# A change to a kernel

A Trainium2 kernel in Tile. Each change is traced through the code before it is run; then its result is given, and at the end why.

## The inputs

The reference program's inputs, by name, type and shape:

~~~text
x: float32 [2, 96, 128, 128]
L0_conv_in_w: float32 [4, 384, 96]
L0_conv_conv_w: float32 [4, 192, 4]
L0_conv_conv_b: float32 [4, 192]
L0_conv_xproj_w: float32 [4, 38, 192]
L0_conv_dt_w: float32 [4, 192, 6]
L0_conv_dt_b: float32 [4, 192]
L0_conv_A_log: float32 [4, 192, 16]
L0_conv_Dp: float32 [4, 192]
L0_conv_outp_w: float32 [4, 96, 192]
L0_conv_fuse_w: float32 [96, 384]
L0_conv_fuse_b: float32 [96]
L0_ffn_W1: float32 [384, 96]
L0_ffn_b1: float32 [384]
L0_ffn_W2: float32 [96, 384]
L0_ffn_b2: float32 [96]
L1_conv_kernel: float32 [96, 96, 3, 3]
L1_ffn_W1: float32 [384, 96]
L1_ffn_b1: float32 [384]
L1_ffn_W2: float32 [96, 384]
L1_ffn_b2: float32 [96]
~~~

## The kernel

This version passes the check below.

~~~python
from contextlib import ExitStack
from functools import partial
import numpy as np
import concourse.bass as bass
import concourse.tile as tile
from concourse import mybir
from concourse._compat import with_exitstack
F32 = mybir.dt.float32
F16 = mybir.dt.float16
BF16 = mybir.dt.bfloat16
F8 = mybir.dt.float8e5
AF = mybir.ActivationFunctionType
ALU = mybir.AluOpType
PSUM = bass.MemoryType.PSUM
DRAM = bass.MemoryType.DRAM
NB = 2
C = 96
W = 128
L = W * W
T = 512
NT = L // T
R = T // W
S = 16
RK = 6
DI = 192
HID = 384
PAIRS = ((0, 2), (1, 3))
NG = 3
COPIES = 16
B_AHEAD = 3
C_AHEAD = 2
AHEAD = 2
BY_POOL = ()
BCO = 32
NBC = 4 * S
@with_exitstack
def tile_metaformer(ctx: ExitStack, tc: tile.TileContext, a: dict, out: bass.AP):
    nc = tc.nc
    cpool = ctx.enter_context(tc.tile_pool(name="const", bufs=1))
    accp = ctx.enter_context(tc.tile_pool(name="accp", bufs=1))
    dpool = ctx.enter_context(tc.tile_pool(name="dram", bufs=2, space=DRAM))
    def const(name, shape):
        t = cpool.tile(list(shape), F32, name=name)
        nc.sync.dma_start(t, a[name])
        return t
    mean_w = cpool.tile([C, C], F32, name="mean_w")
    nc.vector.memset(mean_w, 1.0 / C)
    eps_c = cpool.tile([128, 1], F32, name="eps_c")
    nc.vector.memset(eps_c, 1e-6)
    eps_t = cpool.tile([128, 1], F32, name="eps_t")
    nc.vector.memset(eps_t, 1e-5)
    minus_one = cpool.tile([128, 1], F32, name="minus_one")
    nc.vector.memset(minus_one, -1.0)
    ident = const("ident", (128, 128))
    center = cpool.tile([C, C], F32, name="center")
    nc.vector.tensor_scalar_add(center, ident[0:C, 0:C], -1.0 / C)
    inz = const("inz", (C, 4, DI))
    convb = const("convb", (128, 2, NG))
    bcw = const("bcw", (128, 2, NG, BCO + NBC))
    dtw = const("dtw", (2 * RK, 2, NG * 128))
    dtb = const("dtb", (128, 2, NG))
    fuseb = const("fuseb", (C, 1))
    amat = cpool.tile([128, 2, NG, S], F32, name="amat")
    dmat = cpool.tile([128, 2, NG, 128], F32, name="dmat")
    gmat = cpool.tile([128, 2, NG + 1, C], F32, name="gmat")
    inx = cpool.tile([C, 4, 4, DI], F32, name="inx")
    nc.vector.memset(gmat, 0.0)
    with tc.tile_pool(name="prep", bufs=1) as pp, tc.tile_pool(name="prep_ps", bufs=2, space=PSUM) as pps:
        alog = pp.tile([128, 2, NG, S], F32, name="alog")
        nc.sync.dma_start(alog, a["alog"])
        nc.scalar.activation(alog, alog, AF.Exp)
        nc.vector.tensor_scalar_mul(amat, alog, -1.0)
        dskip = pp.tile([128, 2, NG], F32, name="dskip")
        nc.sync.dma_start(dskip, a["dskip"])
        for pi in range(2):
            for g in range(NG):
                nc.vector.tensor_scalar_mul(dmat[:, pi, g, :], ident, dskip[:, pi, g : g + 1])
        inxw = pp.tile([C, 4, DI], F32, name="inxw")
        nc.sync.dma_start(inxw, a["inx"])
        taps = pp.tile([C, 4, 4, DI], F32, name="taps")
        nc.sync.dma_start(taps, a["taps"].broadcast_to((C, 4, 4, DI)))
        for d in range(4):
            nc.vector.tensor_tensor(inx[:, d], taps[:, d], inxw[:, d, None, :].broadcast_to((C, 4, DI)), ALU.mult)
        outw = pp.tile([C, 4, DI], F32, name="outw")
        nc.sync.dma_start(outw, a["outw"])
        fusew = pp.tile([C, 4, C], F32, name="fusew")
        nc.sync.dma_start(fusew, a["fusew"])
        for pi, (da, db) in enumerate(PAIRS):
            pieces = [
                (slice(0, 128), da, 0, 128),
                (slice(0, 64), da, 128, 192),
                (slice(64, 128), db, 0, 64),
                (slice(0, 128), db, 64, 192),
            ]
            for g, (rows, d, lo, hi) in enumerate(pieces):
                ps = pps.tile([128, C], F32, name="ps")
                nc.tensor.matmul(ps[rows, :], outw[:, d, lo:hi], fusew[:, d, :], start=True, stop=True)
                nc.vector.tensor_copy(gmat[rows, pi, g, :], ps[rows, :])
    def layernorm(x, eps, dst, wp, psp, bufs=2, **cast):
        xm = psp.tile([C, T], F32, name="xm", bufs=bufs)
        nc.tensor.matmul(xm, center, x, start=True, stop=True)
        yield
        sq = wp.tile([C, T], F32, name="sq")
        nc.scalar.activation(sq, xm, AF.Square)
        yield
        v = psp.tile([C, T], F32, name="v")
        nc.tensor.matmul(v, mean_w, sq, start=True, stop=True)
        yield
        rs = wp.tile([C, T], F32, name="rs")
        nc.scalar.activation(rs, v, AF.Ln, bias=eps)
        nc.scalar.activation(rs, rs, AF.Exp, scale=-0.5)
        yield
        if len(dst.shape) == 3:
            xm, rs = (t.rearrange("c (h w) -> c h w", w=W) for t in (xm, rs))
        nc.vector.tensor_tensor(dst, xm, rs, ALU.mult, **cast)
    def together(*streams):
        turn = 0
        streams, done = list(streams), object()
        while streams:
            left = []
            for at, g in streams:
                if turn < at or next(g, done) is not done:
                    left.append((at, g))
            streams = left
            turn += 1
    def in_order(st):
        et = mybir.EngineType
        st.enter_context(tc.manual_schedule(engines={et.Activation, et.DVE, et.Pool, et.PE, et.SP}))
    def normalize(b, acc, xnr, xnc):
        blk = 4 * T
        with ExitStack() as st:
            pool = lambda n, bufs, **kw: st.enter_context(tc.tile_pool(name=n, bufs=bufs, **kw))
            full, wp, psp = pool("n1", 1), pool("n2", 3), pool("n_ps", 3, space=PSUM)
            in_order(st)
            nc.scalar.preload_act_table_set("natural_log_exp_and_others")
            xn = full.tile([C, L], F32, name="xn")
            for j in range(L // blk):
                sl = bass.ts(j, blk)
                nc.sync.dma_start(acc[:, sl], a["x"][b, :, sl])
            def one(r):
                sl = bass.ts(r, T)
                yield from layernorm(acc[:, sl], eps_c[0:C, 0:1], xn[:, sl], wp, psp, 5)
                if (r + 1) % 4 == 0:
                    sl = bass.ts(r // 4, blk)
                    nc.sync.dma_start(xnr[:, sl], xn[:, sl])
            together(*((r, one(r)) for r in range(NT)))
            cols = xn.rearrange("c (h w) -> c w h", w=W)
            for j in range(L // blk):
                stg = wp.tile([C, blk], F32, name="stg")
                half = blk // W // 2
                for i, eng in enumerate((nc.gpsimd.tensor_copy, nc.scalar.copy)):
                    eng(
                        stg[:, i * half * W : (i + 1) * half * W].rearrange("c (w h) -> c w h", h=W),
                        cols[:, j * 2 * half + i * half : j * 2 * half + (i + 1) * half, :],
                    )
                nc.sync.dma_start(xnc[:, bass.ts(j, blk)], stg)
    def mamba(acc, xnr, xnc):
        with ExitStack() as st:
            pool = lambda n, bufs, **kw: st.enter_context(tc.tile_pool(name=n, bufs=bufs, **kw))
            io, one, two, gen = pool("io", 1), pool("one", 1), pool("two", 2), pool("gen", 4)
            ps_w, ps_y, ps_m = (pool(n, k, space=PSUM) for n, k in (("ps_w", 3), ("ps_y", 1), ("ps_m", 1)))
            rows_d = pool("rows_d", 3, space=DRAM)
            hst = one.tile([128, NG, S], F32, name="hst")
            enter = one.tile([128, NG, S], F32, name="enter")
            acc_w = acc.rearrange("c (h w) -> c w h", w=W)
            def misc():
                return ps_m.tile([128, T], F32, name="misc")
            def inproj(pi, g, w, src, taps):
                ps = misc()
                for k in taps:
                    se = {"start": k == taps[0], "stop": k == taps[-1]}
                    for d, rows, lo, hi in (
                        ((0, slice(0, 128), 0, 128),),
                        ((0, slice(0, 64), 128, 192), (1, slice(64, 128), 0, 64)),
                        ((1, slice(0, 128), 64, 192),),
                    )[g]:
                        nc.tensor.matmul(ps[rows, :], w(PAIRS[pi][d], k, lo, hi), src[d][:, k : k + T], **se)
                return ps
            def prologue(pi, i, d):
                rev = pi == 1
                lo = L - (i + 1) * T if rev else i * T
                src = []
                def load():
                    for n, dram in (("xa", xnr), ("xb", xnc)):
                        t = io.tile([C, T + 3], F32, name=n)
                        if i == 0:
                            nc.gpsimd.memset(t[:, T : T + 3] if rev else t[:, 0:3], 0.0)
                            nc.sync.dma_start(t[:, 0:T] if rev else t[:, 3 : T + 3], dram[:, lo : lo + T])
                        else:
                            nc.sync.dma_start(t, dram[:, lo : lo + T + 3] if rev else dram[:, lo - 3 : lo + T])
                        src.append(t[:, ::-1] if rev else t)
                    d["dt"], d["dtu"], d["yg"] = [], [], []
                def conv(g):
                    d["ps"] = inproj(pi, g, lambda dd, k, lo, hi: inx[:, dd, k, lo:hi], src, (0, 1, 2, 3))
                def conv_out(g):
                    if g == 0:
                        d["xc"] = two.tile([128, NG, T], F32, name="xc")
                    nc.scalar.activation(d["xc"][:, g, :], d["ps"], AF.Identity, bias=convb[:, pi, g : g + 1])
                def gate(g):
                    d["ps"] = inproj(pi, g, lambda dd, k, lo, hi: inz[:, dd, lo:hi], src, (3,))
                def gate_out(g):
                    if g == 0:
                        d["sz"] = two.tile([128, NG, T], F32, name="sz")
                    nc.scalar.copy(d["sz"][:, g, :], d["ps"])
                def silu(name):
                    nc.scalar.activation(d[name], d[name], AF.Silu)
                    nc.scalar.preload_act_table_set("natural_log_exp_and_others")
                def rows():
                    d["ps"] = misc()
                    for g in range(NG):
                        nc.tensor.matmul(
                            d["ps"][0 : BCO + NBC, :], bcw[:, pi, g, :], d["xc"][:, g, :], start=g == 0, stop=g == NG - 1
                        )
                def rows_out():
                    d["rows"] = one.tile([BCO + NBC, T], F32, name="rows")
                    nc.scalar.copy(d["rows"], d["ps"][0 : BCO + NBC, :])
                    d["bcd"] = rows_d.tile([2, 2 * COPIES, S + 1, T], F32, name="bcd")
                    for n in range(4):
                        to = d["bcd"][n // 2, n % 2 * COPIES : (n % 2 + 1) * COPIES, 0:S, :]
                        r = d["rows"][BCO + n * S : BCO + (n + 1) * S, None, :].broadcast_to((S, COPIES, T))
                        nc.sync.dma_start(to.rearrange("n s t -> s n t"), r)
                def dt_in(g):
                    d["ps"] = misc()
                    w = dtw[:, pi, g * 128 : (g + 1) * 128]
                    nc.tensor.matmul(d["ps"], w, d["rows"][0 : 2 * RK, :], start=True, stop=True)
                def dt_exp(g):
                    bias = dtb[:, pi, g : g + 1]
                    d["e"] = one.tile([128, T], F32, name="e")
                    nc.scalar.activation(d["e"], d["ps"], AF.Abs, bias=bias)
                    dt = gen.tile([128, T], F32, name="dt")
                    nc.scalar.activation(dt, d["ps"], AF.Relu, bias=bias)
                    nc.scalar.activation(d["e"], d["e"], AF.Exp, scale=-1.0)
                    d["dt"].append(dt)
                def dt_ln(g):
                    d["q"] = one.tile([128, T], F32, name="q")
                    nc.scalar.activation(d["q"], d["e"], AF.Identity, bias=1.0)
                    d["ln"] = one.tile([128, T], F32, name="ln")
                    nc.scalar.activation(d["ln"], d["q"], AF.Ln)
                    nc.scalar.activation(d["q"], d["q"], AF.Identity, bias=minus_one[:, 0:1])
                def dt_q(g):
                    nc.gpsimd.tensor_tensor(d["q"], d["e"], d["q"], ALU.subtract)
                def dt_log(g):
                    nc.gpsimd.tensor_tensor(d["ln"], d["ln"], d["q"], ALU.add)
                def dt_sum(g):
                    nc.gpsimd.tensor_tensor(d["dt"][g], d["dt"][g], d["ln"], ALU.add)
                def dt_u(g):
                    dtu = gen.tile([128, T], F32, name="dtu")
                    nc.gpsimd.tensor_tensor(dtu, d["dt"][g], d["xc"][:, g, :], ALU.mult)
                    d["dtu"].append(dtu)
                at = [(0, 0, load), (8, 1, partial(silu, "xc")), (14, 1, partial(silu, "sz"))]
                at += [(12, 0, rows), (12, 1, rows_out)]
                for g, k in enumerate((4, 5, 6)):
                    at += [(k, 0, partial(conv, g)), (k, 1, partial(conv_out, g))]
                for g, k in enumerate((7, 10, 11)):
                    at += [(k, 0, partial(gate, g)), (k, 1, partial(gate_out, g))]
                for g, k in enumerate((13, 18, 21)):
                    pieces = (0, 0, dt_in), (0, 1, dt_exp), (1, 1, dt_ln), (2, 0, dt_q), (3, 0, dt_log), (3, 0, dt_sum), (4, 0, dt_u)
                    at += [(k + m, where, partial(f, g)) for m, where, f in pieces]
                return sorted(at, key=lambda p: p[:2])
            def row_tile(d, g, s, k, ahead):
                t = gen.tile([128, 4, T], F32, name=f"row{k}", bufs=ahead + 1)
                src = d["bcd"][k, COPIES // 2 * g : COPIES // 2 * g + COPIES, None, s : s + 4, :]
                nc.sync.dma_start(t, src.broadcast_to((COPIES, 128 // COPIES, 4, T)))
                return t
            def entering(pi, d, g):
                nc.scalar.activation(enter[:, g, :], amat[:, pi, g, :], AF.Exp, scale=d["dt"][g][:, 0:1])
                nc.gpsimd.tensor_tensor(enter[:, g, :], enter[:, g, :], hst[:, g, :], ALU.mult)
            def b_part(i, d, g, s, b):
                nc.gpsimd.tensor_tensor(b, d["dtu"][g][:, None, :].broadcast_to((128, 2, T)), b, ALU.mult)
                if i > 0:
                    nc.gpsimd.tensor_tensor(b[:, :, 0], b[:, :, 0], enter[:, g, s : s + 2], ALU.add)
            def decay(pi, d, g, s):
                da = ps_w.tile([128, 2, T], F32, name="da")
                for j in range(2):
                    nc.scalar.activation(da[:, j, :], d["dt"][g], AF.Exp, scale=amat[:, pi, g, s + j : s + j + 1])
                return da
            def scan(j, da, b, h):
                nc.vector.tensor_tensor_scan(h[:, j, :], da[:, j, :], b[:, j, :], 0.0, ALU.mult, ALU.add)
            def sums(s, y, c):
                for j in range(2):
                    nc.tensor.matmul(y, ident, c[:, j, :], start=False, stop=s + j == S - 1)
            def by_pool(s, y, h, c):
                nc.gpsimd.tensor_tensor(c, h, c, ALU.mult)
                sums(s, y, c)
            def gated(pi, d, g, y):
                t = d["sz"][:, g, :]
                nc.vector.tensor_tensor(t, y, t, ALU.mult)
                d["yg"].append(t[:, ::-1] if pi == 1 else t)
            def project(pi, i, d, g):
                lo = L - (i + 1) * T if pi == 1 else i * T
                d["acc"] = acc[:, lo : lo + T] if g == 1 else acc_w[:, lo // W : lo // W + R, :]
                d["po"] = misc()[0:C, :]
                nc.tensor.matmul(d["po"], ident[0:C, 0:C], d["acc"], start=True, stop=False)
                for k in range(2):
                    nc.tensor.matmul(d["po"], gmat[:, pi, 2 * g - 2 + k, :], d["yg"][g - 1 + k], start=False, stop=k == 1)
            def collect(pi, d, g):
                if g == 1 and pi == 0:
                    nc.scalar.activation(d["acc"], d["po"], AF.Identity, bias=fuseb[:, 0:1])
                else:
                    nc.scalar.copy(d["acc"], d["po"] if g == 1 else d["po"].rearrange("c (w h) -> c w h", h=W))
            in_order(st)
            steps = [(pi, i) for pi in range(2) for i in range(NT)]
            units = [(g, s) for g in range(NG) for s in range(0, S, 2)]
            nu = len(units)
            total = nu * len(steps)
            state = [{} for _ in steps]
            todo = {}
            def later(k, where, f, *args):
                todo.setdefault((k, where), []).append(partial(f, *args))
            def issue(k, where):
                for f in todo.pop((k, where), ()):
                    f()
            for _, _, f in prologue(*steps[0], state[0]):
                f()
            bs, cs, das, hs = {}, {}, {}, {}
            def fetch(k, n, ahead, m):
                if k < total:
                    t = row_tile(state[k // nu], *units[k % nu], n, ahead)
                    m[k], m[k + 1] = t[:, 0:2, :], t[:, 2:4, :]
            def feed(k):
                if k < total:
                    n = k // nu
                    b_part(steps[n][1], state[n], *units[k % nu], bs[k])
            def feed_decay(k):
                if k < total:
                    n = k // nu
                    das[k] = decay(steps[n][0], state[n], *units[k % nu])
            ys = {}
            def behind(k):
                n, u = divmod(k, nu)
                (pi, i), d, (g, s) = steps[n], state[n], units[u]
                h, c = hs.pop(k), cs.pop(k)
                if (g, s) not in BY_POOL:
                    nc.vector.tensor_tensor(c, h, c, ALU.mult)
                nc.scalar.copy(hst[:, g, s : s + 2], h[:, :, T - 1])
                if s == 0:
                    if k > 0:
                        pn, pu = divmod(k - 1, nu)
                        gated(steps[pn][0], state[pn], units[pu][0], ys.pop(k - 1))
                    y = ps_y.tile([128, T], F32, name="y")
                    nc.tensor.matmul(y, dmat[:, pi, g, :], d["xc"][:, g, :], start=True, stop=False)
                else:
                    y = ys.pop(k - 1)
                ys[k] = y
                if (g, s) in BY_POOL:
                    later(k + 1, 1, by_pool, s, y, h, c)
                else:
                    sums(s, y, c)
                if k == total - 1:
                    gated(pi, d, g, y)
                if s == S - 2 and g > 0:
                    later(k + 4, 0, project, pi, i, d, g)
                    later(k + 4, 1, collect, pi, d, g)
            for m, (n, ahead) in ((bs, (0, B_AHEAD)), (cs, (1, C_AHEAD))):
                for k in range(ahead):
                    fetch(2 * k, n, ahead, m)
            for k in range(AHEAD):
                feed(k)
                feed_decay(k)
            for k in range(total + 6):
                n, u = divmod(k, nu)
                if u == 0 and n + 1 < len(steps):
                    for m, where, f in prologue(*steps[n + 1], state[n + 1]):
                        later(k + m, where, f)
                    if steps[n + 1][1] > 0:
                        for g in range(NG):
                            later(k + nu - 4 + nu // NG * g, 1, entering, steps[n + 1][0], state[n + 1], g)
                if k % 2 == 0:
                    fetch(k + 2 * B_AHEAD, 0, B_AHEAD, bs)
                feed(k + AHEAD)
                issue(k, 0)
                if k < total:
                    (g, s) = units[u]
                    da, b = das.pop(k), bs.pop(k)
                    hs[k] = b if (g, s) in BY_POOL else da
                    scan(0, da, b, hs[k])
                if 0 < k <= total:
                    behind(k - 1)
                if k < total:
                    scan(1, da, b, hs[k])
                if k % 2 == 0:
                    fetch(k + 2 * C_AHEAD, 1, C_AHEAD, cs)
                feed_decay(k + AHEAD)
                issue(k, 1)
    def ffn_and_conv(b, acc):
        with ExitStack() as st:
            pool = lambda n, bufs, **kw: st.enter_context(tc.tile_pool(name=n, bufs=bufs, **kw))
            one, wp = pool("f1", 1), pool("f2", 3)
            psp = pool("f_ps", 2, space=PSUM)
            in_order(st)
            kw = one.tile([C, 9, C], F32, name="kw")
            nc.sync.dma_start(kw, a["kw"])
            layers = []
            for n in range(2):
                w1f = one.tile([C, HID], F32, name=f"w1f{n}")
                nc.sync.dma_start(w1f, a[f"w1_{n}"])
                w1 = one.tile([C, HID], F8, name=f"w1{n}")
                nc.vector.tensor_copy(w1, w1f, saturate=False)
                w2f = one.tile([128, 3, C], F32, name=f"w2f{n}")
                nc.sync.dma_start(w2f, a[f"w2_{n}"])
                w2 = one.tile([128, 3, C], F8, name=f"w2{n}")
                nc.vector.tensor_copy(w2, w2f, saturate=False)
                bs = []
                for name, rows, cols in ((f"b1_{n}", 128, 3), (f"b2_{n}", C, 1)):
                    bf = one.tile([rows, cols], F32, name=f"f{name}")
                    nc.sync.dma_start(bf, a[name])
                    b8 = one.tile([rows, cols], F8, name=f"q{name}")
                    nc.vector.tensor_copy(b8, bf, saturate=False)
                    bq = one.tile([rows, cols], F32, name=name)
                    nc.vector.tensor_copy(bq, b8)
                    bs.append(bq)
                layers.append((w1, w2, *bs))
            pad = one.tile([C, W + 2, W + 2], F32, name="pad")
            for edge in (pad[:, 0, :], pad[:, W + 1, :], pad[:, :, 0], pad[:, :, W + 1]):
                nc.gpsimd.memset(edge, 0.0)
            def ffn(n, r):
                w1, w2, b1, b2 = layers[n]
                x = acc[:, r * T : (r + 1) * T]
                xq = wp.tile([C, T], F8, name="xq")
                yield from layernorm(x, eps_t[0:C, 0:1], xq, wp, psp, saturate=False)
                yield
                ph, h16 = [None] * 3, [None] * 3
                hq = wp.tile([128, 3, T], F8, name="hq")
                def up(m):
                    ph[m] = psp.tile([128, T], F32, name="ph", bufs=3)
                    nc.tensor.matmul(ph[m], w1[:, m * 128 : (m + 1) * 128], xq, start=True, stop=True)
                def half(m):
                    h16[m] = wp.tile([128, T], F16, name="h16", bufs=6)
                    nc.scalar.copy(h16[m], ph[m])
                def relu(m):
                    nc.vector.tensor_scalar(h16[m], h16[m], b1[:, m : m + 1], 0.0, ALU.add, ALU.max)
                    nc.vector.tensor_copy(hq[:, m, :], h16[m], saturate=False)
                up(0), up(1)
                yield
                half(0), half(1), up(2)
                yield
                relu(0), relu(1), half(2)
                yield
                relu(2)
                po = psp.tile([C, T], F32, name="po", tag="v")
                for m in range(3):
                    nc.tensor.matmul(po, w2[:, m, :], hq[:, m, :], start=m == 0, stop=m == 2)
                yield
                y16 = wp.tile([C, T], F16, name="y16")
                nc.scalar.copy(y16, po)
                yield
                nc.vector.tensor_scalar(y16, y16, b2[:, 0:1], None, ALU.add)
                nc.gpsimd.tensor_tensor(x, x, y16, ALU.add)
                if n == 1:
                    nc.sync.dma_start(out[b, :, r * T : (r + 1) * T], x)
            def conv(r):
                pc = psp.tile([C, T], F32, name="pc", bufs=1)
                for t in range(9):
                    ky, kx = t // 3, t % 3
                    rows = pad[:, r * R + ky : (r + 1) * R + ky, kx : kx + W]
                    nc.tensor.matmul(pc, kw[:, t, :], rows, start=t == 0, stop=t == 8)
                    yield
                sl = slice(r * T, (r + 1) * T)
                nc.vector.tensor_tensor(acc[:, sl], acc[:, sl], pc, ALU.add)
            def to_pad(r):
                return layernorm(
                    acc[:, r * T : (r + 1) * T], eps_c[0:C, 0:1],
                    pad[:, 1 + r * R : 1 + (r + 1) * R, 1 : 1 + W], wp, psp,
                )
            stages = ((0, 0, partial(ffn, 0)), (3, 0, conv), (4, 1, partial(ffn, 1)), (1, 5, to_pad))
            for r in range(NT + 4):
                together(*((at, f(r - lag)) for lag, at, f in stages if 0 <= r - lag < NT))
    for b in range(NB):
        acc = accp.tile([C, L], F32, name="acc")
        xnr = dpool.tile([C, L], F32, name="xnr")
        xnc = dpool.tile([C, L], F32, name="xnc")
        normalize(b, acc, xnr, xnc)
        mamba(acc, xnr, xnc)
        ffn_and_conv(b, acc)
def _layout(v):
    f = np.float32
    order = [d for pair in PAIRS for d in pair]
    rows = lambda w: w[order].reshape(2, NG, 128, -1).transpose(2, 0, 1, 3)
    xw = v["L0_conv_xproj_w"]
    bcw = np.zeros((2, 2 * DI, BCO + NBC), f)
    dtw = np.zeros((2 * RK, 2, 2 * DI), f)
    for pi, pair in enumerate(PAIRS):
        for k, d in enumerate(pair):
            at = slice(k * DI, (k + 1) * DI)
            for j in range(2):
                to = slice(BCO + (2 * j + k) * S, BCO + (2 * j + k + 1) * S)
                bcw[pi, at, to] = xw[d, RK + j * S : RK + (j + 1) * S].T
            bcw[pi, at, k * RK : (k + 1) * RK] = xw[d, :RK].T
            dtw[k * RK : (k + 1) * RK, pi, at] = v["L0_conv_dt_w"][d].T
    grouped = lambda w: w.reshape(2, NG, 128, -1).transpose(2, 0, 1, 3)
    out = {
        "x": v["x"].reshape(NB, C, L),
        "ident": np.eye(128, dtype=f),
        "inx": v["L0_conv_in_w"][:, :DI].transpose(2, 0, 1),
        "inz": v["L0_conv_in_w"][:, DI:].transpose(2, 0, 1),
        "taps": v["L0_conv_conv_w"].transpose(0, 2, 1)[None],
        "convb": rows(v["L0_conv_conv_b"])[..., 0],
        "bcw": grouped(bcw),
        "dtw": dtw,
        "dtb": rows(v["L0_conv_dt_b"])[..., 0],
        "alog": rows(v["L0_conv_A_log"]),
        "dskip": rows(v["L0_conv_Dp"])[..., 0],
        "outw": v["L0_conv_outp_w"].transpose(1, 0, 2),
        "fusew": v["L0_conv_fuse_w"].reshape(C, 4, C).transpose(2, 1, 0),
        "fuseb": v["L0_conv_fuse_b"].reshape(C, 1),
        "kw": v["L1_conv_kernel"].transpose(1, 2, 3, 0).reshape(C, 9, C),
    }
    for n in range(2):
        p = f"L{n}_ffn_"
        out[f"w1_{n}"] = v[p + "W1"].T
        out[f"b1_{n}"] = v[p + "b1"].reshape(3, 128).T
        out[f"w2_{n}"] = v[p + "W2"].T.reshape(3, 128, C).transpose(1, 0, 2)
        out[f"b2_{n}"] = v[p + "b2"].reshape(C, 1)
    return {k: np.ascontiguousarray(w) for k, w in out.items()}
def kernel(**inputs):
    import concourse.bacc as bacc
    from concourse.bass_utils import run_bass_kernel_spmd as run
    nc = bacc.Bacc("TRN2", target_bir_lowering=False, num_devices=1)
    arrays, args = {}, {}
    for name, w in _layout({k: np.asarray(w) for k, w in inputs.items()}).items():
        arrays[f"in_{name}_dram"] = w
        args[name] = nc.dram_tensor(f"in_{name}_dram", w.shape, mybir.dt.from_np(w.dtype), kind="ExternalInput").ap()
    out = nc.dram_tensor("out_0_dram", (NB, C, L), F32, kind="ExternalOutput").ap()
    with tile.TileContext(nc) as tc:
        tile_metaformer(tc, args, out)
    r = run(nc, [arrays], core_ids=[0])
    return r.results[0]["out_0_dram"].reshape(NB, C, W, W)
~~~

## The check

Each version is built for the chip and then run in the instruction-level simulator with its race detector on. The run must end, and the outputs must be finite and agree with the reference within bounds. A version can fail by a data race, a semaphore race, a deadlock, NaN or inf, wrong values, a read of memory that it has not written, or a refusal by the build. The simulator fills memory that was never written with NaN and refuses most reads of bytes that still belong to an earlier tile. Tile gives a tile its slot at its first write; tiles of one tag take their slots in the order in which the code first writes them, while other ready work may be reordered; a deadlock over slots is found when the kernel is built.

## Change 1, to the kernel above

~~~diff
--- before.py
+++ after.py
@@ -214,6 +214,7 @@
                 def rows_out():
                     d["rows"] = one.tile([BCO + NBC, T], F32, name="rows")
                     nc.scalar.copy(d["rows"], d["ps"][0 : BCO + NBC, :])
+                def rows_to_dram():
                     d["bcd"] = rows_d.tile([2, 2 * COPIES, S + 1, T], F32, name="bcd")
                     for n in range(4):
                         to = d["bcd"][n // 2, n % 2 * COPIES : (n % 2 + 1) * COPIES, 0:S, :]
@@ -247,14 +248,14 @@
                     dtu = gen.tile([128, T], F32, name="dtu")
                     nc.gpsimd.tensor_tensor(dtu, d["dt"][g], d["xc"][:, g, :], ALU.mult)
                     d["dtu"].append(dtu)
-                at = [(0, 0, load), (8, 1, partial(silu, "xc")), (14, 1, partial(silu, "sz"))]
-                at += [(12, 0, rows), (12, 1, rows_out)]
-                for g, k in enumerate((4, 5, 6)):
-                    at += [(k, 0, partial(conv, g)), (k, 1, partial(conv_out, g))]
-                for g, k in enumerate((7, 10, 11)):
-                    at += [(k, 0, partial(gate, g)), (k, 1, partial(gate_out, g))]
-                for g, k in enumerate((13, 18, 21)):
-                    pieces = (0, 0, dt_in), (0, 1, dt_exp), (1, 1, dt_ln), (2, 0, dt_q), (3, 0, dt_log), (3, 0, dt_sum), (4, 0, dt_u)
+                at = [(0, 0, load), (7, 1, partial(silu, "xc")), (12, 1, partial(silu, "sz"))]
+                at += [(12, 1, rows), (13, 0, rows_out), (13, 1, rows_to_dram)]
+                for g, (k, where) in enumerate(((3, 0), (4, 1), (6, 0))):
+                    at += [(k, where, partial(conv, g)), (k + 1, where, partial(conv_out, g))]
+                for g, k in enumerate((9, 10, 11)):
+                    at += [(k, 1, partial(gate, g)), (k + 1, 0, partial(gate_out, g))]
+                for g, k in enumerate((14, 17, 20)):
+                    pieces = (0, 1, dt_in), (1, 0, dt_exp), (1, 1, dt_ln), (3, 0, dt_q), (4, 0, dt_log), (4, 0, dt_sum), (5, 0, dt_u)
                     at += [(k + m, where, partial(f, g)) for m, where, f in pieces]
                 return sorted(at, key=lambda p: p[:2])
             def row_tile(d, g, s, k, ahead):
~~~

### Trace

1. Hunks in order.
 - Hunk 1 splits `rows_out`: `rows_to_dram` now holds the `bcd` tile (pool `rows_d`) and its four DMAs from `d["rows"]`.
 - Hunk 2 moves the prologue offsets. `silu` goes to (7,1) and (12,1); `rows` (12,1), `rows_out` (13,0), `rows_to_dram` (13,1).
 - Conv moves to (3,0), (4,1), (6,0), with each `conv_out` one trip later. Gates go to (9..11,1), with `gate_out` at (k+1,0).
 - `dt_in` goes to (14,1), (17,1), (20,1), `dt_exp` half a trip later, and the Pool pieces to +3, +4, +5. Conv, gate, rows and dt all use tag `misc` in `ps_m`, which has one slot.

2. Does the sorted list keep each producer before its consumer? In order: conv0 (3,0), out0 (4,0), conv1 (4,1), out1 (5,1), conv2 (6,0), out2 (7,0), silu xc (7,1). Then gate0 (9,1), out (10,0), gate1 (10,1), out (11,0), gate2 (11,1), out (12,0), silu sz (12,1), rows (12,1), rows_out (13,0), rows_to_dram (13,1). `d["xc"]` is complete before `rows`, `d["sz"]` before its silu, and `d["rows"]` is copied before its DMAs. Within one prologue, every `misc` tile is read before the next one is created, so `d["ps"]` is never overwritten early.

3. Do the dt pieces clobber `d["e"]`, `d["q"]` or `d["ln"]`? For g=0: dt_in (14,1), dt_exp (15,0), dt_ln (15,1), dt_q (17,0), dt_log and dt_sum (18,0), dt_u (19,0). For g=1: dt_in (17,1), dt_exp (18,0), dt_ln (18,1). `d["e"]` is replaced at (18,0), after dt_q of g=0 has used it. `d["q"]` and `d["ln"]` are replaced at (18,1), after dt_log and dt_sum of g=0. For g=2 everything shifts by 3, the same spacing. No name is overwritten too soon.

4. Are the results ready for the scan? With `nu` = 24, next-step unit 0 is fed at trip 22; `dtu[0]` is made at 19. `bcd` is written at 13, and the first next-step row fetch is at trip 18. `dtu[1]` comes at 22 and is first fed at 24+8-2 = 30; `dtu[2]` comes at 25 and is first fed at 38. `entering` for g=0 at (20,1) reads `dt[0]`, summed at 18. These close.

5. Do the four `gen` slots of `dt` suffice? New dt0 at 15 takes the fourth slot. New dt1 at 18 takes the slot of old dt0, whose last decay is issued at trip 5. New dt2 at 21 takes that of old dt1, whose last decay is at 13. This closes.

6. The one-slot `misc` tag is also used from outside the prologue: `d["po"] = misc()[0:C, :]` in `project`. It is registered by `later(k + 4, 0, project, pi, i, d, g)` and `later(k + 4, 1, collect, pi, d, g)` when s = 14 and g > 0. Units with s = 14 there are u = 15 and u = 23. Hence project lands at offset (19,0), collect at (19,1), and for g=2 at 23+4 = 27, which is offset (3,0) of the next step, with collect at (3,1).

7. Offset 19: the neighbouring users are dt_in1 (17,1) with dt_exp1 (18,0), and dt_in2 (20,1) with dt_exp2 (21,0). Project and collect at 19 lie between closed pairs. No clash here.

8. Offset 3: conv0 is now at (3,0) with its reader at (4,0). Which is issued first at trip 27? At trip 24, `if u == 0` registers the prologue of step 2, so `todo[(27,0)]` gets `conv(0)` first. Later in the same trip, `behind(k - 1)`, i.e. `behind(23)`, appends `project` to `todo[(27,0)]`. `issue(27, 0)` therefore runs conv(0), then project. The two use different state dictionaries, so no name is lost; the slot is the matter.

9. Orders at trips 27 and 28, under `in_order(st)`, which names PE and Activation in `manual_schedule`:
 - PE: twelve... the count of conv0 matmuls is corrected: g=0 has one piece and four taps, so four matmuls into misc tile A; then project's identity matmul, the first write of misc tile B.
 - ACT: collect at (27,1) reads B; conv_out(0) at (28,0) reads A.
 With `ps_m` at one buffer, B gets its slot only after A is released, and A's release includes conv_out(0).

10. Can anything break the chain? Project waits for conv_out(0). Conv_out(0) stands behind collect in the in-order ACT stream. Collect reads `d["po"]`, so it waits for project. The circle is project → conv_out(0) → collect → project. Both engines are held to the written order, so reordering cannot move conv_out forward. The Trainium skill's PSUM page, too, gives ScalarE a strict FIFO queue. No second slot exists, as the tuple `("ps_m", 1)` shows.

11. Does the same happen at trip 3? There, step 0's unit 23 has not run, so no project is pending; conv0 at (3,0) and conv_out at (4,0) pass. The first meeting is trip 27, when steps 0, 1 and 2 all exist, and it recurs with every later step that has a following prologue. The former placement had conv0 at (4,0), after collect at (3,1), so the two tiles never overlapped.

12. Weighing: the dataflow, dt slots and row fetches close. The slot circle on `misc` at trip 27 is certain on every schedule and follows from the written order alone. The forecast is a deadlock over the slot, expected to be found while the kernel is built.

Verdict before the run: it deadlocks (chance of passing: 3 in 100).

### Result

The version deadlocked.

~~~text
DeadlockException: Deadlock detected!
Tile acc_31938 (needed by I-31954, InstDMACopy from kernel.py::139) is waiting for a slot of tag 'acc' (without tag= or offset=, a tile's tag is its name) of pool 'accp' (bufs=1); all of that tag's slots are held by acc_148.
Tile misc_1147 (needed by I-1148, InstMatmult from kernel.py::294) is waiting for a slot of tag 'misc' (without tag= or offset=, a tile's tag is its name) of pool 'ps_m' (bufs=1); all of that tag's slots are held by misc_1142.
Tile row1_1173 (needed by I-1174, InstDMACopy from kernel.py::264) is waiting for a slot of tag 'row1' (without tag= or offset=, a tile's tag is its name) of pool 'gen' (bufs=3); all of that tag's slots are held by row1_1071, row1_1104, row1_1135.
If the tiles on a line above must be live at the same time, raise bufs= for their tag or give some of them another tag.
  line 525, in kernel: with tile.TileContext(nc) as tc:
~~~

## Trying a fix

Steps 8 to 10 found this circle: misc_1142 is conv(0)'s tile, the numbers 1143 to 1146 fit its four matmuls, and I-1148 is project's first write of misc_1147. The repair must open conv(0)'s tile after project's and before conv(1)'s; (3, 1) does both.

~~~diff
--- before.py
+++ after.py
@@ -251,5 +251,5 @@
                 at = [(0, 0, load), (7, 1, partial(silu, "xc")), (12, 1, partial(silu, "sz"))]
                 at += [(12, 1, rows), (13, 0, rows_out), (13, 1, rows_to_dram)]
-                for g, (k, where) in enumerate(((3, 0), (4, 1), (6, 0))):
+                for g, (k, where) in enumerate(((3, 1), (4, 1), (6, 0))):
                     at += [(k, where, partial(conv, g)), (k + 1, where, partial(conv_out, g))]
                 for g, k in enumerate((9, 10, 11)):
~~~

At trip 27 project now writes first; conv(0) waits on PE for collect, which ACT can issue without passing conv_out(0). At offset (4, 1) the stable sort keeps conv_out(0) before conv(1), so d["ps"] is read before it is replaced and the slot is free in turn. The remaining risk is a later fault hidden by this deadlock, but the other misc pairs, the dt slots and the row fetches recount cleanly. Chance of passing: 93 in 100.

The patched version passed the check.

The run confirms that moving conv(0) and `conv_out(0)` half a trip clears the deadlock; the patched version was not run on a chip. It cures the fault and keeps the one-trip spacing. It gives up the gap before conv(1), now issued right behind `conv_out(0)` at `(4, 1)`. "The repair must open conv(0)'s tile after project's" is too strong: `conv_out(0)` alone at `(3, 1)`, registered ahead of collect, would also open the circle.

## Why change 1 failed

With one slot, a tile's last reader must not stand, on its in-order engine, behind anything that waits for the next tile of the tag. The rule comes from the code (bufs=1, the order that `in_order(st)` fixes) and from the message. The passing kernel had conv0 at `(4, 0)`, after collect at `(3, 1)`, which protected these lines. The `row1` and `acc` lines are likely consequences.

On a chip. The build stops while the instructions are being ordered, so no program exists and nothing reaches a chip.

The trace in hindsight. The forecast of a deadlock was right. Steps 8 to 10 decided it, and they hold on recounting. Steps 3 to 5 also hold, and the patched version passed with those placements unchanged.

Step 10 relied on `manual_schedule` holding the written order, whose body is not printed; the message and the passing run agree with that reading. The recurrence claimed in step 11 was not seen by itself, since the build stopped. The trace named no second fault, and the run showed none.

To carry over. When a change shifts stages that share a one-slot tag in an in-order schedule, list every user of the tag, those queued from another step included, in issue order. Check that each tile's last reader stands on its engine ahead of anything that waits for the next tile.
